# A change to a kernel

A Trainium2 kernel in raw Bass. Each change is traced through the code before it is run; then its result is given, and at the end why.

## The inputs

The reference program's inputs, by name, type and shape:

~~~text
x: float32 [4, 512, 512]
ctx_1024: float32 [4, 512, 256]
L0_xattn_Wq: float32 [128, 256]
L0_xattn_bq: float32 [128]
L0_xattn_Wk: float32 [128, 256]
L0_xattn_bk: float32 [128]
L0_ffn_w1: float32 [2048, 512]
L0_ffn_b1: float32 [2048]
L0_ffn_w2: float32 [512, 2048]
L0_ffn_b2: float32 [512]
~~~

## The kernel

This version passes the check below. Parts that the changes do not touch are left out, as marked.

~~~python
from contextlib import ExitStack
import concourse.bass as bass
from concourse import mybir
from concourse.alu_op_type import AluOpType as ALU
ACT = mybir.ActivationFunctionType
AX = mybir.AxisListType
F32 = mybir.dt.float32
F16 = mybir.dt.float16
U8 = mybir.dt.uint8
I32 = mybir.dt.int32
LN_SCALE = 2.0 ** 10
PROB_SCALE = 2.0 ** 15
HIDDEN_TOP = 2.0 ** 14
LN_EPS = 1e-5
QUANT_EPS = 1e-8
WARM_UP = 10
WARM_UP_2 = 4
ROUND = 1.5 * 2.0 ** 23
def xattn_ffn(nc, x, ctx_in, Wq, bq, Wk, bk, w1, b1, w2, b2, out):
    B, L, D = x.shape
    C = ctx_in.shape[2]
    H = Wq.shape[0]
    F = w1.shape[0]
    P = 128
    NT = L // P
    NC = C // P
    ND = D // P
    NF = F // P
    Q = 4
    R = P // Q
    NCH = 8
    WN = F * D // P
    CH = WN // NCH
    GROUPS = NF // 4
    EARLY = 2
    LAST = B - 1
    B1, W1, W2 = 0, 1, 2
    assert ctx_in.shape[1] == L and D == L and H == P and D == ND * P and B == 4
    with ExitStack() as stack:
        def sb(name, shape, dt=F32):
            return stack.enter_context(nc.sbuf_tensor(name, shape, dt))
        def sem(name):
            return stack.enter_context(nc.semaphore(name))
        x_sb = sb("x_sb", [P, B, NT, D])
        w1_raw = sb("w1_raw", [P, NF, D])
        w2_raw = sb("w2_raw", [P, ND, F])
        w1T = sb("w1T", [P, NF, ND, P], F16)
        x2T = sb("x2T", [P, 2, 2, 2, ND, L // 2], F16)
        gT_hi = sb("gT_hi", [P, NF, L], F16)
        gT_lo = sb("gT_lo", [P, NF, L], F16)
        xn = sb("xn", [P, NT, D])
        probs = sb("probs", [P, NT, D])
        x2n = sb("x2n", [P, NT, D])
        W_raw = x2n[:, 0:2, 0:C]
        W_columns = W_raw.rearrange("p s (i k) -> p s k i", k=NC)
        ctx_sb = sb("ctx_sb", [P, L // R, C // Q])
        ctxT = sb("ctxT", [P, NC, L])
        qkT = sb("qkT", [P, 2, L])
        WT = sb("WT", [P, 2, NC, H])
        abs_out = sb("abs_out", [P, CH], U8)
        b2_sb = sb("b2_sb", [P, D])
        ident = sb("ident", [P, P])
        ones = sb("ones", [P, P])
        b1_rows = ones[0:NF]
        b1_col = sb("b1_col", [P, NF])
        b1_abs = sb("b1_abs", [P, NF])
        bqk = sb("bqk", [P, 2])
        bound = sb("bound", [P, 1])
        h_scale = sb("h_scale", [P, 1])
# ... lines 70 to 91 left out
        ST = 2 * NT * D
# ... lines 93 to 96 left out
        N_TERNARY = 4
        def x2_stage(b):
            return lo_stage[:, 0] if b == 0 else w1_stage[:, b % 2]
        def xn_stage(b):
            return w2_stage[:, 0]
        def probs_stage(b):
            return w2_stage[:, 1]
        def stage_tile(stage, v, t):
            return stage[:, v].rearrange("p (j t m) -> p t j m", j=ND, t=NT)[:, t]
        def x2_stage_tile(b, v, t):
            return x2_stage(b)[:, v].rearrange("p (h j t m) -> p h t j m", h=2, j=ND, t=NT // 2)[:, t // 2, t % 2]
        def by_blocks(tile):
            return tile.rearrange("p (j m) -> p j m", j=ND)
        turned = [w1T[:].rearrange("p k j f -> p (k j f)"), gT_hi[:].rearrange("p k t -> p (k t)"),
                  w2_flat.bitcast(F16)[:, 2 * ST:4 * ST]]
        def turned_half(b, n):
            return turned[min(b, EARLY)][:, n * ST:(n + 1) * ST].rearrange("p (v j t) -> p v j t", v=2, j=ND)
        def xnT(b):
            return turned_half(b, 0)
        def probsT(b):
            return turned_half(b, 1)
        ps_t = [stack.enter_context(nc.psum_tensor(f"ps_t{i}", [P, L], F32)) for i in range(4)]
        ps_e = [stack.enter_context(nc.psum_tensor(f"ps_e{i}", [P, L], F32)) for i in range(4)]
        W_here, b1_here, bqk_here, ctx_here = sem("W_here"), sem("b1_here"), sem("bqk_here"), sem("ctx_here")
        x_here = [sem(f"x_here{b}") for b in range(B)]
        w_here = [[sem(f"w{m + 1}_here{h}") for h in range(2)] for m in range(2)]
        b2_here, out_done = sem("b2_here"), sem("out_done")
        w1T_here = [sem(f"w1T_here{c}") for c in range(NCH)]
        w2T_here = [sem(f"w2T_here{c}") for c in range(NCH)]
        x2T_here = [sem(f"x2T_here{b}") for b in range(B)]
        xnT_here = [sem(f"xnT_here{b}") for b in range(EARLY, B)]
        probsT_here = [sem(f"probsT_here{b}") for b in range(EARLY, B)]
        ident_zero, ident_done = sem("ident_zero"), sem("ident_done")
        rstd_done, xn_done = sem("rstd_done"), sem("xn_done")
        rstd2_done, x2n_done = sem("rstd2_done"), sem("x2n_done")
        scaled, rounded = sem("scaled"), sem("rounded")
        probs_done, b2_added = sem("probs_done"), sem("b2_added")
        WT_ready, b1T_ready, total_ready = sem("WT_ready"), sem("b1T_ready"), sem("total_ready")
        qk_ready, scores_ready = sem("qk_ready"), sem("scores_ready")
        xnT_ready, probsT_ready, attn_ready = sem("xnT_ready"), sem("probsT_ready"), sem("attn_ready")
        hidden_ready, y_ready = sem("hidden_ready"), sem("y_ready")
        WT_done, qkT_done, exp_done, abs_done = sem("WT_done"), sem("qkT_done"), sem("exp_done"), sem("abs_done")
        probsT_hi_done, xnT_hi_done = sem("probsT_hi_done"), sem("xnT_hi_done")
        x2_hi_done, xn_hi_done, probs_hi_done = sem("x2_hi_done"), sem("xn_hi_done"), sem("probs_hi_done")
        gelu_done, gT_hi_done = sem("gelu_done"), sem("gT_hi_done")
        zeros_done, ones_done = sem("zeros_done"), sem("ones_done")
        ln_step, ln2_step, minus_half_done = sem("ln_step"), sem("ln2_step"), sem("minus_half_done")
        xn0_read = sem("xn0_read")
        ctxT_ready, b1_col_done, b1_abs_done = sem("ctxT_ready"), sem("b1_col_done"), sem("b1_abs_done")
        stats_done, mv_done = sem("stats_done"), sem("mv_done")
        stats2_done, mv2_done = sem("stats2_done"), sem("mv2_done")
        max_done, inv_done, x2_done, y_done = sem("max_done"), sem("inv_done"), sem("x2_done"), sem("y_done")
        abs_row_done, total_read, inv_scale_done = sem("abs_row_done"), sem("total_read"), sem("inv_scale_done")
        tern_done = sem("tern_done")
        bound_step, h_scale_done = sem("bound_step"), sem("h_scale_done")
        x2_lo_done, xn_lo_done, probs_lo_done = sem("x2_lo_done"), sem("xn_lo_done"), sem("probs_lo_done")
        bank_read = [sem(f"bank_read{j}") for j in range(4)]
        N_PROBS0, N_XN1, N_PROBS1 = 0, 1, 2
        def n_hidden(b, g):
            return 3 + GROUPS * b + g
        def xn_bank(b, j):
            return ps_e[j] if b == 0 else ps_t[j]
        def qk_bank(b, s):
            return ps_t[s] if b in (1, EARLY) else ps_e[s]
        def scores_bank(b, t):
            return ps_e[t] if b <= EARLY else ps_e[t % 2]
        def chunk_source(m, c):
            if m == 0:
                return w1_flat[:, c * CH:(c + 1) * CH]
            return w2_raw[:, :, 2 * P * c:2 * P * (c + 1)]
        def chunk_whole(m, c):
            src = chunk_source(m, c)
            if m == 0:
                return src.bitcast(F16)[:, 0:CH]
            return src.bitcast(F16)[:, :, 0:2 * P]
        HALVES = (slice(0, D // 2), slice(D // 2, D))
        LAST_BANKS = (ps_e[3], ps_e[0])
        def y_bank(b, t):
            return ps_e[t] if b == 0 else ps_e[2 + t % 2]
        def attn_bank(b, t):
            return ps_e[t] if b < EARLY else ps_e[t % 2]
        x_tiles = x.rearrange("b (t p) d -> b p t d", p=P)
        ctx_view = ctx_in.rearrange("b (tb r) (q c) -> b q r tb c", r=R, q=Q)
        out_tiles = out.rearrange("b (t p) d -> b p t d", p=P)
        w_views = [w1.rearrange("(k p) d -> p k d", p=P), w2.rearrange("(j p) f -> p j f", p=P)]
        b1_view = b1.rearrange("(k c) -> k c", k=NF)
        raws = [w1_raw, w2_raw]
        block = stack.enter_context(nc.Block())
        @block.sync
        def _(sp):
            def load_ctx(b):
                if b:
                    sp.wait_ge(ctxT_ready, b)
                for q in range(Q):
                    sp.dma_start(ctx_sb[q * R:(q + 1) * R], ctx_view[b, q]).then_inc(ctx_here, 16)
            def load_x(b):
                sp.dma_start(x_sb[:, b], x_tiles[b]).then_inc(x_here[b], 16)
            def load_w(m, h):
                n = raws[m].shape[1] // 4
                for i in (2 * h, 2 * h + 1):
                    sp.dma_start(raws[m][:, i * n:(i + 1) * n, :], w_views[m][:, i * n:(i + 1) * n, :]).then_inc(w_here[m][h], 16)
            def turn(dst, stage, v, here):
                sp.dma_start_transpose(dst[:, v].rearrange("p j (t k) -> p (j t) k", t=NT), stage[:, v]).then_inc(here, 16)
            def turn_x2(b):
                if b >= 2:
                    sp.wait_ge(hidden_ready, NF * (b - 1))
                for v, done in enumerate((x2_hi_done, x2_lo_done)):
                    sp.wait_ge(done, NT * (b + 1))
                    sp.dma_start_transpose(x2T[:, b % 2, v].rearrange("p h j (t k) -> p (h j t) k", k=P),
                                           x2_stage(b)[:, v]).then_inc(x2T_here[b], 16)
            def turn_first_x2(h):
                for v, done in enumerate((x2_hi_done, x2_lo_done)):
                    sp.wait_ge(done, NT // 2 * (h + 1))
                    sp.dma_start_transpose(x2T[:, 0, v, h].rearrange("p j (t k) -> p (j t) k", k=P),
                                           x2_stage(0)[:, v, h * NT * D // 2:(h + 1) * NT * D // 2]).then_inc(x2T_here[0], 16)
            def turn_xn(b):
                if b > EARLY:
                    sp.wait_ge(attn_ready, NT * b)
                sp.wait_ge(xn_hi_done, NT * (b - EARLY + 1))
                turn(xnT(b), xn_stage(b), 0, xnT_here[b - EARLY])
                sp.wait_ge(xn_lo_done, NT * (b - EARLY + 1))
                turn(xnT(b), xn_stage(b), 1, xnT_here[b - EARLY])
            def turn_probs(b):
                sp.wait_ge(probs_hi_done, NT * (b - EARLY + 1))
                turn(probsT(b), probs_stage(b), 0, probsT_here[b - EARLY])
                sp.wait_ge(probs_lo_done, NT * (b - EARLY + 1))
                turn(probsT(b), probs_stage(b), 1, probsT_here[b - EARLY])
            def turn_w1(c):
                sp.wait_ge(tern_done, c + 1)
                sp.dma_start_transpose(w1T[:, 2 * c:2 * c + 2].rearrange("p k j f -> p (k j) f"),
                                       chunk_whole(0, c)).then_inc(w1T_here[c], 16)
            def turn_w2(c):
                if c == 0:
                    for n in range(NCH // 2):
                        sp.wait_ge(w1T_here[n], 16)
                sp.wait_ge(tern_done, NCH + c + 1)
                sp.dma_start_transpose(w2T[:, 2 * c:2 * c + 2].rearrange("p k (j e) -> p (k j) e", j=ND),
                                       w2_ternary[:, c % N_TERNARY]).then_inc(w2T_here[c], 16)
            def store(b, tiles=range(NT)):
                for t in tiles:
                    sp.wait_ge(y_done, NT * b + t + 1)
                    sp.dma_start(out_tiles[b, :, t], x_sb[:, b, t]).then_inc(out_done, 16)
            load_ctx(0)
            load_x(0)
            sp.dma_start(bqk[:, 0:1], bq.rearrange("(p a) -> p a", a=1)).then_inc(bqk_here, 16)
            sp.dma_start(bqk[:, 1:2], bk.rearrange("(p a) -> p a", a=1)).then_inc(bqk_here, 16)
            load_ctx(1)
            load_x(1)
            load_w(0, 0)
            load_w(0, 1)
            load_w(1, 0)
            load_w(1, 1)
            load_ctx(2)
            sp.dma_start(b2_sb[:], b2.rearrange("(a d) -> a d", a=1).to_broadcast([P, D])).then_inc(b2_here, 16)
            load_x(2)
            load_x(3)
            turn_first_x2(0)
            turn_w1(0)
            turn_first_x2(1)
# ... lines 256 to 271 left out
            for n, columns in enumerate(HALVES):
                sp.wait_ge(y_done, NT * B + n)
                sp.dma_start(out_tiles[LAST, :, NT - 1, columns], x_sb[:, LAST, NT - 1, columns]).then_inc(out_done, 16)
            sp.wait_ge(out_done, 16 * (B * NT + 1))
        @block.gpsimd
        def _(pool):
            def inverse_std(c, ve, r, step, n, done):
                pool.wait_ge(step, 2 * n + 2)
                nc.gpsimd.tensor_tensor(r[:, c], ve[:, c], minus_half[:, c], ALU.pow).then_inc(done, 1)
                pool.wait_ge(done, n + 1)
            def layernorm(b):
                inverse_std(slice(0, NT), var_eps, rstd, ln_step, b, rstd_done)
                if 0 < b <= EARLY:
                    pool.wait_ge(xnT_ready, ND * b)
                elif b > EARLY:
                    pool.wait_ge(xn_hi_done, NT * (b - EARLY))
                    pool.wait_ge(xn_lo_done, NT * (b - EARLY))
                for t in range(NT):
                    nc.gpsimd.tensor_scalar(xn[:, t], x_sb[:, b, t], neg_mean[:, t:t + 1], rstd[:, t:t + 1],
                                            ALU.add, ALU.mult).then_inc(xn_done, 1)
            def layernorm2(b, tiles=range(NT), step=None):
                inverse_std(slice(tiles[0], tiles[-1] + 1), var_eps2, rstd2, ln2_step, b + 1 if step is None else step,
                            rstd2_done)
                if b:
                    pool.wait_ge(x2_hi_done, NT * b)
                    pool.wait_ge(x2_lo_done, NT * b)
                else:
                    pool.wait_ge(WT_ready, 1)
                for t in tiles:
                    nc.gpsimd.tensor_scalar(x2n[:, t], x_sb[:, b, t], neg_mean2[:, t:t + 1], rstd2[:, t:t + 1],
                                            ALU.add, ALU.mult).then_inc(x2n_done, 1)
            def normalise_probs(b):
                for t in range(NT):
                    pool.wait_ge(inv_done, NT * b + t + 1)
                    nc.gpsimd.tensor_scalar(probs[:, t], probs[:, t], row_inv[:, t:t + 1], PROB_SCALE,
                                            ALU.mult, ALU.mult).then_inc(probs_done, 1)
            def add_b2(b):
                if b == 0:
                    pool.wait_ge(b2_here, 16)
                for t in range(NT):
                    pool.wait_ge(x2n_done, NT * b + t + 1)
                    nc.gpsimd.tensor_tensor(x_sb[:, b, t], x_sb[:, b, t], b2_sb[:], ALU.add).then_inc(b2_added, 1)
            def round_weights(m):
                pool.wait_ge(inv_scale_done, m + 1)
                for c in range(NCH):
                    src = chunk_source(m, c)
                    nc.gpsimd.tensor_scalar(src, src, inv_scale[:, m:m + 1], ROUND, ALU.mult,
                                            ALU.add).then_inc(scaled, 1)
                    pool.wait_ge(scaled, NCH * m + c + 1)
                    nc.gpsimd.tensor_scalar(chunk_whole(m, c), src, -ROUND, 1.0, ALU.add,
                                            ALU.mult).then_inc(rounded, 1)
            nc.gpsimd.memset(ident[:], 0.0).then_inc(ident_zero, 1)
            pool.wait_ge(ident_zero, 1)
            nc.gpsimd.affine_select(out=ident[:], in_=ident[:], compare_op=ALU.not_equal, fill=1.0, base=0,
# ... lines 326 to 336 left out
            layernorm2(1)
            layernorm(2)
            normalise_probs(2)
            add_b2(1)
            layernorm2(2)
            layernorm(3)
            normalise_probs(3)
            add_b2(2)
            layernorm2(3)
            add_b2(3)
        @block.tensor
        def _(pe):
            def warm_up(times):
                for _ in range(times):
                    nc.tensor.matmul(ps_e[0][:], gT_lo[:, 0, 0:P], gT_lo[:, 0], start=True, stop=True)
            def project(b, free):
                pe.wait_ge(ctxT_ready, b + 1)
                for s in range(2):
                    free(s)
                    for k in range(NC):
                        mm = nc.tensor.matmul(qk_bank(b, s)[:], WT[:, s, k], ctxT[:, k], start=(k == 0),
                                              stop=(k == NC - 1))
                    mm.then_inc(qk_ready, 1)
            def scores(b, tiles, free):
                pe.wait_ge(qkT_done, 2 * b + 2)
                for t in tiles:
                    free(t)
                    nc.tensor.matmul(scores_bank(b, t)[:], qkT[:, 0, t * P:(t + 1) * P], qkT[:, 1], start=True,
                                     stop=True).then_inc(scores_ready, 1)
            def turn_xn(b):
                pe.wait_ge(xn_done, NT * b + NT)
                for j in range(ND):
                    if b:
                        pe.wait_ge(bank_read[j], N_XN1)
                    else:
                        pe.wait_ge(exp_done, j + 1)
                    for t in range(NT):
                        mm = nc.tensor.transpose(xn_bank(b, j)[:, t * P:(t + 1) * P], xn[:, t, j * P:(j + 1) * P], ident[:])
                    mm.then_inc(xnT_ready, 1)
            def turn_probs(b):
                pe.wait_ge(probs_done, NT * b + NT)
                for j in range(NT):
                    if b:
                        pe.wait_ge(bank_read[j], N_PROBS1)
                    elif j < 2:
                        pe.wait_ge(qkT_done, 2 + j + 1)
                    elif j == 3:
                        pe.wait_ge(total_read, B1 + 1)
                    for t in range(NT):
                        mm = nc.tensor.transpose(ps_t[j][:, t * P:(t + 1) * P], probs[:, t, j * P:(j + 1) * P], ident[:])
                    mm.then_inc(probsT_ready, 1)
            def total(m, bank):
                pe.wait_ge(ones_done, 1)
                pe.wait_ge(abs_row_done, m + 1)
                nc.tensor.matmul(bank[:, 0:1], ones[:], abs_row[:, m:m + 1], start=True, stop=True).then_inc(total_ready, 1)
            def attend(b, free, tiles):
                for t in tiles:
                    free(t)
                    for n, (u, v) in enumerate(((0, 0), (1, 0), (0, 1))):
                        for j in range(NT):
                            if t == 0 and b < EARLY:
# ... lines 398 to 405 left out
                                if n == 2:
                                    pe.wait_ge(bank_read[j], (N_PROBS1 if b else N_PROBS0) + 1)
                            if t == 0 and b >= EARLY and n == 0 and j == 0:
                                pe.wait_ge(xnT_here[b - EARLY], 32)
                                pe.wait_ge(probsT_here[b - EARLY], 32)
                            mm = nc.tensor.matmul(attn_bank(b, t)[:], xnT(b)[:, u, j, t * P:(t + 1) * P],
                                                  probsT(b)[:, v, j], start=(n == 0 and j == 0),
                                                  stop=(n == 2 and j == NT - 1))
                    mm.then_inc(attn_ready, 1)
            def hidden(b, g):
                if g == 0:
                    pe.wait_ge(x2T_here[b], 32 if b else 64)
                for t in range(4):
                    if b == 0 and t % 2 == 0:
# ... lines 420 to 424 left out
                    for v in range(2):
                        for j in range(ND):
                            mm = nc.tensor.matmul(ps_t[t][:], w1T[:, k, j], x2T[:, b % 2, v, :, j],
                                                  start=(v == 0 and j == 0), stop=(v == 1 and j == ND - 1))
                    mm.then_inc(hidden_ready, 1)
            def first_output():
                for k in range(NF):
# ... lines 432 to 434 left out
                    for t in range(NT):
                        if k == 0:
                            pe.wait_ge(exp_done, NT * EARLY + t + 1)
                        for part in (gT_hi, gT_lo):
                            mm = nc.tensor.matmul(y_bank(0, t)[:], part[:, k, t * P:(t + 1) * P], w2T[:, k],
                                                  start=(k == 0 and part is gT_hi), stop=(k == NF - 1 and part is gT_lo))
                        if k == NF - 1:
                            mm.then_inc(y_ready, 1)
            def output(b, t):
                pe.wait_ge(y_done, NT * b + t - 1)
                for k in range(NF):
                    if t == 0:
                        pe.wait_ge(bank_read[k % 4], n_hidden(b, k // 4) + 1)
                    for part in (gT_hi, gT_lo):
                        mm = nc.tensor.matmul(y_bank(b, t)[:], part[:, k, t * P:(t + 1) * P], w2T[:, k],
                                              start=(k == 0 and part is gT_hi), stop=(k == NF - 1 and part is gT_lo))
                mm.then_inc(y_ready, 1)
            def last_output(half, columns):
                for k in range(NF):
                    for part in (gT_hi, gT_lo):
                        mm = nc.tensor.matmul(LAST_BANKS[half][:, columns], part[:, k, (NT - 1) * P:NT * P],
                                              w2T[:, k, columns], start=(k == 0 and part is gT_hi),
                                              stop=(k == NF - 1 and part is gT_lo))
                mm.then_inc(y_ready, 1)
            pe.wait_ge(zeros_done, 1)
            warm_up(WARM_UP)
            pe.wait_ge(ident_done, 1)
            pe.wait_ge(W_here, 16 * 2)
            for s in range(2):
                for k in range(NC):
                    mm = nc.tensor.transpose(ps_e[2][:, (2 * s + k) * P:(2 * s + k + 1) * P],
                                             W_columns[:, s, k], ident[:])
            mm.then_inc(WT_ready, 1)
            pe.wait_ge(b1_here, 16)
            nc.tensor.transpose(ps_e[3][:, 0:NF], b1_rows[:], ident[0:NF, 0:NF]).then_inc(b1T_ready, 1)
            warm_up(WARM_UP_2)
            pe.wait_ge(WT_done, 1)
            project(0, lambda s: None)
            total(B1, ps_t[3])
            def free(t):
                if t == 3:
                    pe.wait_ge(b1_col_done, 1)
            scores(0, range(NT), free)
            project(1, lambda k: None)
            turn_xn(0)
            turn_probs(0)
            scores(1, range(NT), lambda t: pe.wait_ge(xn0_read, t + 1))
            turn_xn(1)
            attend(0, lambda t: pe.wait_ge(exp_done, NT + t + 1), [0, 1])
            turn_probs(1)
            attend(0, lambda t: pe.wait_ge(exp_done, NT + t + 1), [2, 3])
            pe.wait_ge(bank_read[3], N_PROBS1 + 1)
            total(W1, ps_t[3])
            attend(1, lambda t: pe.wait_ge(x2_done, t + 1), range(3))
            project(2, lambda s: pe.wait_ge(bank_read[s], N_PROBS1 + 1))
            attend(1, lambda t: pe.wait_ge(x2_done, t + 1), [3])
            pe.wait_ge(total_read, W1 + 1)
            total(W2, ps_t[3])
            scores(2, range(NT), lambda t: pe.wait_ge(x2_done, NT + t + 1))
            def scores_free(b):
                def free(t):
                    if t >= 2:
                        pe.wait_ge(exp_done, NT * b + t - 1)
                return free
            def attend_free(b):
                def free(t):
                    if b == EARLY and t < 2:
                        pe.wait_ge(y_done, t + 1)
                    elif t < 2:
                        pe.wait_ge(exp_done, NT * b + t + 3)
                    else:
                        pe.wait_ge(x2_done, NT * b + t - 1)
                return free
# ... lines 508 to 510 left out
            for b in (1, 2):
# ... lines 512 to 519 left out
                if b == 1:
                    project(3, lambda s: pe.wait_ge(x2_done, NT * 2 + s + 3))
                    output(b, 0)
                    scores(3, (0, 1), scores_free(3))
# ... lines 524 to 530 left out
            for g in range(GROUPS):
                hidden(LAST, g)
            for t in range(NT - 1):
                output(LAST, t)
            for half, columns in enumerate(HALVES):
                if half == 0:
                    pe.wait_ge(y_done, NT * LAST + 2)
                else:
                    pe.wait_ge(x2_done, NT * B)
                last_output(half, columns)
        @block.scalar
        def _(act):
            def copy_qk(b):
                for s in range(2):
                    act.wait_ge(qk_ready, 2 * b + s + 1)
                    nc.scalar.activation(qkT[:, s], qk_bank(b, s)[:], ACT.Identity,
                                         bias=bqk[:, s:s + 1]).then_inc(qkT_done, 1)
            def exps(b, tiles=range(NT)):
                for t in tiles:
                    act.wait_ge(max_done, NT * b + t + 1)
                    nc.scalar.activation(probs[:, t], scores_bank(b, t)[:], ACT.Exp, bias=row_max[:, t:t + 1],
                                         accum_out=row_sum[:, t:t + 1]).then_inc(exp_done, 1)
            def high_turned_probs(b):
                for j in range(NT):
                    act.wait_ge(probsT_ready, NT * b + j + 1)
                    nc.scalar.copy(probsT(b)[:, 0, j], ps_t[j][:]).then_inc(probsT_hi_done, 1)
            def high_turned_xn(b):
                for j in range(ND):
                    act.wait_ge(xnT_ready, ND * b + j + 1)
                    nc.scalar.copy(xnT(b)[:, 0, j], xn_bank(b, j)[:]).then_inc(xnT_hi_done, 1)
            def high_x2(b, tiles=range(NT)):
                if b == 1:
                    act.wait_ge(w1T_here[6], 16)
                    act.wait_ge(w1T_here[7], 16)
                elif b == 2:
                    for n in range(N_TERNARY):
                        act.wait_ge(w2T_here[NCH - 1 - n], 16)
                elif b == 3:
                    act.wait_ge(x2T_here[1], 32)
                for t in tiles:
                    act.wait_ge(x2n_done, NT * b + t + 1)
                    nc.scalar.copy(x2_stage_tile(b, 0, t), by_blocks(x2n[:, t])).then_inc(x2_hi_done, 1)
            def high_xn(b):
                if b == EARLY:
                    act.wait_ge(tern_done, 2 * NCH)
                else:
                    act.wait_ge(xnT_here[0], 32)
                    act.wait_ge(probsT_here[0], 32)
                for t in range(NT):
                    act.wait_ge(xn_done, NT * b + t + 1)
                    nc.scalar.copy(stage_tile(xn_stage(b), 0, t), by_blocks(xn[:, t])).then_inc(xn_hi_done, 1)
            def high_probs(b):
                for t in range(NT):
                    act.wait_ge(probs_done, NT * b + t + 1)
                    nc.scalar.copy(stage_tile(probs_stage(b), 0, t), by_blocks(probs[:, t])).then_inc(probs_hi_done, 1)
            def sum_abs(m, chunks):
                flat = raws[m][:].rearrange("p a b -> p (a b)")
                for c in chunks:
                    if c % (NCH // 2) == 0:
                        act.wait_ge(w_here[m][c // (NCH // 2)], 16 * 2)
                    if m or c:
                        act.wait_ge(abs_done, NCH * m + c)
                    nc.scalar.activation(abs_out[:], flat[:, c * CH:(c + 1) * CH], ACT.Abs,
                                         accum_out=abs_sum[:, m, c:c + 1]).then_inc(abs_done, 1)
            def gelus(b, g):
                for pair in range(2):
                    for t in (2 * pair, 2 * pair + 1):
                        k = 4 * g + t
                        act.wait_ge(hidden_ready, NF * b + k + 1)
                        nc.scalar.activation(ps_t[t][:], ps_t[t][:], ACT.Gelu, scale=1.0 / LN_SCALE,
                                             bias=b1_col[:, k:k + 1]).then_inc(gelu_done, 1)
                    for t in (2 * pair, 2 * pair + 1):
                        k = 4 * g + t
                        act.wait_ge(gelu_done, NF * b + k + 1)
                        nc.scalar.activation(gT_hi[:, k], ps_t[t][:], ACT.Identity,
                                             scale=h_scale[:, 0:1]).then_inc(gT_hi_done, 1)
            act.dma_start(W_raw[:, 0, :], Wq).then_inc(W_here, 16)
            act.dma_start(W_raw[:, 1, :], Wk).then_inc(W_here, 16)
            act.dma_start(b1_rows[:], b1_view).then_inc(b1_here, 16)
            act.wait_ge(WT_ready, 1)
            nc.scalar.copy(WT[:].rearrange("p s k h -> p (s k h)"), ps_e[2][:]).then_inc(WT_done, 1)
            act.wait_ge(bqk_here, 16 * 2)
            copy_qk(0)
            exps(0)
            copy_qk(1)
            high_turned_xn(0)
            high_turned_probs(0)
            sum_abs(0, (0, 1))
            exps(1)
            high_turned_xn(1)
            sum_abs(0, (2, 3, 4, 5))
            high_turned_probs(1)
            sum_abs(0, (6, 7))
            high_x2(0, (0, 1))
            sum_abs(1, (0, 1, 2))
# ... lines 626 to 629 left out
            exps(2)
            act.wait_ge(h_scale_done, 1)
            for g in range(GROUPS):
                gelus(0, g)
# ... lines 634 to 639 left out
            high_x2(2)
            exps(3, (0, 1))
            high_xn(3)
            exps(3, (2, 3))
            high_probs(3)
            for g in range(GROUPS):
                gelus(2, g)
            high_x2(3)
            for g in range(GROUPS):
                gelus(3, g)
        @block.vector
        def _(dve):
            def turn_ctx(b):
                dve.wait_ge(ctx_here, 16 * Q * (b + 1))
                if b:
                    dve.wait_ge(qk_ready, 2 * b)
                nc.vector.transpose(ctxT[:].rearrange("p k (tb r) -> p tb k r", r=R),
                                    ctx_sb[:].rearrange("p tb (c k) -> p tb k c", c=R)).then_inc(ctxT_ready, 1)
            def low_turned_probs(b, tiles=range(NT)):
                for j in tiles:
                    dve.wait_ge(probsT_hi_done, NT * b + j + 1)
                    nc.vector.tensor_tensor(probsT(b)[:, 1, j], ps_t[j][:], probsT(b)[:, 0, j],
                                            ALU.subtract).then_inc(bank_read[j], 1)
            def low_turned_xn(b):
                for j in range(ND):
                    dve.wait_ge(xnT_hi_done, ND * b + j + 1)
                    nc.vector.tensor_tensor(xnT(b)[:, 1, j], xn_bank(b, j)[:], xnT(b)[:, 0, j],
                                            ALU.subtract).then_inc(bank_read[j] if b else xn0_read, 1)
            def low_x2(b, tiles=range(NT)):
                if b == 3:
                    dve.wait_ge(x2T_here[1], 32)
                for t in tiles:
                    dve.wait_ge(x2_hi_done, NT * b + t + 1)
                    nc.vector.tensor_tensor(x2_stage_tile(b, 1, t), by_blocks(x2n[:, t]),
                                            x2_stage_tile(b, 0, t), ALU.subtract).then_inc(x2_lo_done, 1)
            def low_xn(b):
                if b > EARLY:
                    dve.wait_ge(xnT_here[0], 32)
                    dve.wait_ge(probsT_here[0], 32)
                for t in range(NT):
                    dve.wait_ge(xn_hi_done, NT * (b - EARLY) + t + 1)
                    nc.vector.tensor_tensor(stage_tile(xn_stage(b), 1, t), by_blocks(xn[:, t]),
                                            stage_tile(xn_stage(b), 0, t), ALU.subtract).then_inc(xn_lo_done, 1)
            def low_probs(b):
                for t in range(NT):
                    dve.wait_ge(probs_hi_done, NT * (b - EARLY) + t + 1)
                    nc.vector.tensor_tensor(stage_tile(probs_stage(b), 1, t), by_blocks(probs[:, t]),
                                            stage_tile(probs_stage(b), 0, t), ALU.subtract).then_inc(probs_lo_done, 1)
            def maximum(b, t):
                dve.wait_ge(scores_ready, NT * b + t + 1)
                nc.vector.tensor_reduce(row_max[:, t:t + 1], scores_bank(b, t)[:], AX.X, ALU.max,
                                        negate=True).then_inc(max_done, 1)
            def inverse(b, t):
                dve.wait_ge(exp_done, NT * b + t + 1)
                nc.vector.reciprocal(row_inv[:, t:t + 1], row_sum[:, t:t + 1]).then_inc(inv_done, 1)
            def scaled_moments(c, mv_t, ve, nm, step):
                nc.vector.tensor_scalar(ve[:, c], mv_t[:, c, 1], LN_EPS, LN_SCALE ** -2, ALU.add, ALU.mult).then_inc(step, 1)
                nc.vector.tensor_scalar(nm[:, c], mv_t[:, c, 0], -1.0, None, ALU.mult).then_inc(step, 1)
            def moments(b):
                dve.wait_ge(x_here[b], 16)
                for t in range(NT):
                    nc.vector.bn_stats(stats[:, t], x_sb[:, b, t]).then_inc(stats_done, 1)
                for t in range(NT):
                    dve.wait_ge(stats_done, NT * b + t + 1)
                    nc.vector.bn_aggr(mv[:, t], stats[:, t]).then_inc(mv_done, 1)
                if b:
                    dve.wait_ge(xn_done, NT * b)
                dve.wait_ge(mv_done, NT * (b + 1))
                scaled_moments(slice(0, NT), mv, var_eps, neg_mean, ln_step)
            def residual(b, t):
                dve.wait_ge(attn_ready, NT * b + t + 1)
                nc.vector.scalar_tensor_tensor(out=x_sb[:, b, t], in0=attn_bank(b, t)[:],
                                               scalar=1.0 / (LN_SCALE * PROB_SCALE), in1=x_sb[:, b, t],
                                               op0=ALU.mult, op1=ALU.add).then_inc(x2_done, 1)
            def moments2(b, t):
                dve.wait_ge(x2_done, NT * b + t + 1)
                nc.vector.bn_stats(stats2[:, t], x_sb[:, b, t]).then_inc(stats2_done, 1)
            def aggregate2(b, tiles=range(NT)):
                for t in tiles:
                    dve.wait_ge(stats2_done, NT * b + t + 1)
                    nc.vector.bn_aggr(mv2[:, t], stats2[:, t]).then_inc(mv2_done, 1)
                c = slice(tiles[0], tiles[-1] + 1)
                if b:
                    dve.wait_ge(x2n_done, NT * b)
                dve.wait_ge(mv2_done, NT * b + c.stop)
                scaled_moments(c, mv2, var_eps2, neg_mean2, ln2_step)
            def abs_rows(m):
                dve.wait_ge(abs_done, NCH * m)
                nc.vector.tensor_reduce(abs_row[:, m:m + 1], abs_sum[:, m - 1], AX.X, ALU.add).then_inc(abs_row_done, 1)
            def quantiser_scale(m, bank):
                dve.wait_ge(total_ready, m + 1)
                nc.vector.tensor_scalar(scale[:, m - 1:m], bank[:, 0:1], 1.0 / (F * D), QUANT_EPS,
                                        ALU.mult, ALU.max).then_inc(total_read, 1)
                dve.wait_ge(total_read, m + 1)
                nc.vector.reciprocal(inv_scale[:, m - 1:m], scale[:, m - 1:m]).then_inc(inv_scale_done, 1)
            def b1_columns():
                dve.wait_ge(b1T_ready, 1)
                nc.vector.tensor_copy(b1_col[:], ps_e[3][:, 0:NF]).then_inc(b1_col_done, 1)
                nc.vector.memset(ones[:], 1.0).then_inc(ones_done, 1)
                dve.wait_ge(b1_col_done, 1)
                nc.vector.tensor_scalar(b1_abs[:].bitcast(I32), b1_col[:].bitcast(I32), 0x7FFFFFFF, None,
                                        ALU.bitwise_and).then_inc(b1_abs_done, 1)
                dve.wait_ge(b1_abs_done, 1)
                nc.vector.tensor_reduce(abs_row[:, B1:B1 + 1], b1_abs[:], AX.X, ALU.add).then_inc(abs_row_done, 1)
            def scale_gelu():
                dve.wait_ge(total_ready, B1 + 1)
                nc.vector.tensor_scalar(bound[:], ps_t[3][:, 0:1], float(D + 1), None, ALU.add).then_inc(total_read, 1)
                dve.wait_ge(total_read, B1 + 1)
                nc.vector.tensor_scalar(bound[:].bitcast(I32), bound[:].bitcast(I32), 0x7F800000, None,
                                        ALU.bitwise_and).then_inc(bound_step, 1)
                dve.wait_ge(bound_step, 1)
                nc.vector.tensor_scalar(h_unscale[:], bound[:], 1.0 / HIDDEN_TOP, None, ALU.mult).then_inc(bound_step, 1)
                dve.wait_ge(bound_step, 2)
                nc.vector.reciprocal(h_scale[:], h_unscale[:]).then_inc(h_scale_done, 1)
# ... lines 754 to 768 left out
            def low_gelus(b, tiles):
                for k in tiles:
                    t = k % 4
                    dve.wait_ge(gT_hi_done, NF * b + k + 1)
                    nc.vector.scalar_tensor_tensor(out=gT_lo[:, k], in0=ps_t[t][:], scalar=h_scale[:, 0:1],
                                                   in1=gT_hi[:, k], op0=ALU.mult, op1=ALU.subtract).then_inc(bank_read[t], 1)
            def result(b, t):
                dve.wait_ge(y_ready, NT * b + t + 1)
                dve.wait_ge(b2_added, NT * b + t + 1)
                nc.vector.scalar_tensor_tensor(out=x_sb[:, b, t], in0=y_bank(b, t)[:],
                                               scalar=h_unscale[:, 0:1], in1=x_sb[:, b, t],
                                               op0=ALU.mult, op1=ALU.add).then_inc(y_done, 1)
            nc.vector.memset(gT_lo[:, 0], 0.0).then_inc(zeros_done, 1)
            nc.vector.memset(minus_half[:], -0.5).then_inc(minus_half_done, 1)
            turn_ctx(0)
            b1_columns()
            moments(0)
            turn_ctx(1)
            scale_gelu()
            maximum(0, 0)
            maximum(0, 1)
            maximum(0, 2)
            inverse(0, 0)
            maximum(0, 3)
            for t in range(1, NT):
                inverse(0, t)
            moments(1)
# ... lines 796 to 925 left out
_INS = ["x", "ctx_1024", "L0_xattn_Wq", "L0_xattn_bq", "L0_xattn_Wk", "L0_xattn_bk",
        "L0_ffn_w1", "L0_ffn_b1", "L0_ffn_w2", "L0_ffn_b2"]
def kernel(**inputs):
# ... lines 929 to 933 left out
    for name in _INS:
        a = np.ascontiguousarray(inputs[name])
        arrays[f"in_{name}"] = a
        args.append(nc.dram_tensor(f"in_{name}", a.shape, mybir.dt.from_np(a.dtype), kind="ExternalInput").ap())
    shape = arrays["in_x"].shape
    out = nc.dram_tensor("out", shape, F32, kind="ExternalOutput").ap()
# ... lines 940 to 943 left out
~~~

## The check

Each version is built for the chip and then run in the instruction-level simulator with its race detector on. The run must end, and the outputs must be finite and agree with the reference within bounds. A version can fail by a data race, a semaphore race, a deadlock, NaN or inf, wrong values, a read of memory that it has not written, or a refusal by the build. The simulator fills memory that was never written with NaN and refuses most reads of bytes that still belong to an earlier tile.

## Change 1, to the kernel above

~~~diff
--- before.py
+++ after.py
@@ -14,7 +14,6 @@
 LN_EPS = 1e-5
 QUANT_EPS = 1e-8
 WARM_UP = 10
-WARM_UP_2 = 4
 ROUND = 1.5 * 2.0 ** 23
 def xattn_ffn(nc, x, ctx_in, Wq, bq, Wk, bk, w1, b1, w2, b2, out):
     B, L, D = x.shape
@@ -54,6 +53,8 @@
         W_raw = x2n[:, 0:2, 0:C]
         W_columns = W_raw.rearrange("p s (i k) -> p s k i", k=NC)
         ctx_sb = sb("ctx_sb", [P, L // R, C // Q])
+        ctx0_rows = ctx_sb[:].rearrange("p a b -> p (a b)").rearrange("p (t c) -> p t c", t=NT)
+        ctx0_columns = ctx0_rows.rearrange("p t (i k) -> p t k i", k=NC)
         ctxT = sb("ctxT", [P, NC, L])
         qkT = sb("qkT", [P, 2, L])
         WT = sb("WT", [P, 2, NC, H])
@@ -118,6 +119,7 @@
         ps_t = [stack.enter_context(nc.psum_tensor(f"ps_t{i}", [P, L], F32)) for i in range(4)]
         ps_e = [stack.enter_context(nc.psum_tensor(f"ps_e{i}", [P, L], F32)) for i in range(4)]
         W_here, b1_here, bqk_here, ctx_here = sem("W_here"), sem("b1_here"), sem("bqk_here"), sem("ctx_here")
+        ctx0_here = [sem(f"ctx0_here{h}") for h in range(2)]
         x_here = [sem(f"x_here{b}") for b in range(B)]
         w_here = [[sem(f"w{m + 1}_here{h}") for h in range(2)] for m in range(2)]
         b2_here, out_done = sem("b2_here"), sem("out_done")
@@ -132,6 +134,7 @@
         scaled, rounded = sem("scaled"), sem("rounded")
         probs_done, b2_added = sem("probs_done"), sem("b2_added")
         WT_ready, b1T_ready, total_ready = sem("WT_ready"), sem("b1T_ready"), sem("total_ready")
+        ctx0T_ready = sem("ctx0T_ready")
         qk_ready, scores_ready = sem("qk_ready"), sem("scores_ready")
         xnT_ready, probsT_ready, attn_ready = sem("xnT_ready"), sem("probsT_ready"), sem("attn_ready")
         hidden_ready, y_ready = sem("hidden_ready"), sem("y_ready")
@@ -142,6 +145,7 @@
         zeros_done, ones_done = sem("zeros_done"), sem("ones_done")
         ln_step, ln2_step, minus_half_done = sem("ln_step"), sem("ln2_step"), sem("minus_half_done")
         xn0_read = sem("xn0_read")
+        ctx0T_done = sem("ctx0T_done")
         ctxT_ready, b1_col_done, b1_abs_done = sem("ctxT_ready"), sem("b1_col_done"), sem("b1_abs_done")
         stats_done, mv_done = sem("stats_done"), sem("mv_done")
         stats2_done, mv2_done = sem("stats2_done"), sem("mv2_done")
@@ -184,9 +188,12 @@
         block = stack.enter_context(nc.Block())
         @block.sync
         def _(sp):
+            def load_ctx0():
+                rows = ctx_in[0].rearrange("(t p) c -> p t c", p=P)
+                for h in range(2):
+                    sp.dma_start(ctx0_rows[:, 2 * h:2 * h + 2], rows[:, 2 * h:2 * h + 2]).then_inc(ctx0_here[h], 16)
             def load_ctx(b):
-                if b:
-                    sp.wait_ge(ctxT_ready, b)
+                sp.wait_ge(ctxT_ready, b)
                 for q in range(Q):
                     sp.dma_start(ctx_sb[q * R:(q + 1) * R], ctx_view[b, q]).then_inc(ctx_here, 16)
             def load_x(b):
@@ -236,10 +243,10 @@
                 for t in tiles:
                     sp.wait_ge(y_done, NT * b + t + 1)
                     sp.dma_start(out_tiles[b, :, t], x_sb[:, b, t]).then_inc(out_done, 16)
-            load_ctx(0)
-            load_x(0)
+            load_ctx0()
             sp.dma_start(bqk[:, 0:1], bq.rearrange("(p a) -> p a", a=1)).then_inc(bqk_here, 16)
             sp.dma_start(bqk[:, 1:2], bk.rearrange("(p a) -> p a", a=1)).then_inc(bqk_here, 16)
+            load_x(0)
             load_ctx(1)
             load_x(1)
             load_w(0, 0)
@@ -346,9 +353,22 @@
             add_b2(3)
         @block.tensor
         def _(pe):
-            def warm_up(times):
-                for _ in range(times):
-                    nc.tensor.matmul(ps_e[0][:], gT_lo[:, 0, 0:P], gT_lo[:, 0], start=True, stop=True)
+            def first_projection():
+                for h in range(2):
+                    pe.wait_ge(ctx0_here[h], 16)
+                    for k in range(NC):
+                        for t in (2 * h, 2 * h + 1):
+                            mm = nc.tensor.transpose(ps_t[k][:, t * P:(t + 1) * P], ctx0_columns[:, t, k], ident[:])
+                        if h == 1:
+                            mm.then_inc(ctx0T_ready, 1)
+                pe.wait_ge(WT_done, 1)
+                pe.wait_ge(ctx0T_done, 1)
+                for s in (1, 0):
+                    nc.tensor.matmul(qk_bank(0, s)[:], WT[:, s, 0], ctxT[:, 0], start=True, stop=False)
+                pe.wait_ge(ctxT_ready, 1)
+                for s in (1, 0):
+                    nc.tensor.matmul(qk_bank(0, s)[:], WT[:, s, 1], ctxT[:, 1], start=False,
+                                     stop=True).then_inc(qk_ready, 1)
             def project(b, free):
                 pe.wait_ge(ctxT_ready, b + 1)
                 for s in range(2):
@@ -358,7 +378,7 @@
                                               stop=(k == NC - 1))
                     mm.then_inc(qk_ready, 1)
             def scores(b, tiles, free):
-                pe.wait_ge(qkT_done, 2 * b + 2)
+                pe.wait_ge(qkT_done, 2 * b + 3 if b else 2)
                 for t in tiles:
                     free(t)
                     nc.tensor.matmul(scores_bank(b, t)[:], qkT[:, 0, t * P:(t + 1) * P], qkT[:, 1], start=True,
@@ -379,7 +399,7 @@
                     if b:
                         pe.wait_ge(bank_read[j], N_PROBS1)
                     elif j < 2:
-                        pe.wait_ge(qkT_done, 2 + j + 1)
+                        pe.wait_ge(qkT_done, 3 + j + 1)
                     elif j == 3:
                         pe.wait_ge(total_read, B1 + 1)
                     for t in range(NT):
@@ -457,7 +477,8 @@
                                               stop=(k == NF - 1 and part is gT_lo))
                 mm.then_inc(y_ready, 1)
             pe.wait_ge(zeros_done, 1)
-            warm_up(WARM_UP)
+            for _ in range(WARM_UP):
+                nc.tensor.matmul(ps_e[0][:], gT_lo[:, 0, 0:P], gT_lo[:, 0], start=True, stop=True)
             pe.wait_ge(ident_done, 1)
             pe.wait_ge(W_here, 16 * 2)
             for s in range(2):
@@ -465,16 +486,16 @@
                     mm = nc.tensor.transpose(ps_e[2][:, (2 * s + k) * P:(2 * s + k + 1) * P],
                                              W_columns[:, s, k], ident[:])
             mm.then_inc(WT_ready, 1)
+            first_projection()
             pe.wait_ge(b1_here, 16)
             nc.tensor.transpose(ps_e[3][:, 0:NF], b1_rows[:], ident[0:NF, 0:NF]).then_inc(b1T_ready, 1)
-            warm_up(WARM_UP_2)
-            pe.wait_ge(WT_done, 1)
-            project(0, lambda s: None)
-            total(B1, ps_t[3])
             def free(t):
-                if t == 3:
+                if t == 1:
+                    pe.wait_ge(qkT_done, 3)
+                elif t == 3:
                     pe.wait_ge(b1_col_done, 1)
             scores(0, range(NT), free)
+            total(B1, ps_t[3])
             project(1, lambda k: None)
             turn_xn(0)
             turn_probs(0)
@@ -540,6 +561,11 @@
                 last_output(half, columns)
         @block.scalar
         def _(act):
+            def copy_first_qk():
+                for s, columns, n in ((1, slice(0, L), 1), (0, slice(0, P), 2), (0, slice(P, L), 2)):
+                    act.wait_ge(qk_ready, n)
+                    nc.scalar.activation(qkT[:, s, columns], qk_bank(0, s)[:, columns], ACT.Identity,
+                                         bias=bqk[:, s:s + 1]).then_inc(qkT_done, 1)
             def copy_qk(b):
                 for s in range(2):
                     act.wait_ge(qk_ready, 2 * b + s + 1)
@@ -610,7 +636,7 @@
             act.wait_ge(WT_ready, 1)
             nc.scalar.copy(WT[:].rearrange("p s k h -> p (s k h)"), ps_e[2][:]).then_inc(WT_done, 1)
             act.wait_ge(bqk_here, 16 * 2)
-            copy_qk(0)
+            copy_first_qk()
             exps(0)
             copy_qk(1)
             high_turned_xn(0)
@@ -649,10 +675,13 @@
                 gelus(3, g)
         @block.vector
         def _(dve):
+            def copy_turned_ctx0():
+                for k, done in enumerate((ctx0T_done, ctxT_ready)):
+                    dve.wait_ge(ctx0T_ready, k + 1)
+                    nc.vector.tensor_copy(ctxT[:, k], ps_t[k][:]).then_inc(done, 1)
             def turn_ctx(b):
-                dve.wait_ge(ctx_here, 16 * Q * (b + 1))
-                if b:
-                    dve.wait_ge(qk_ready, 2 * b)
+                dve.wait_ge(ctx_here, 16 * Q * b)
+                dve.wait_ge(qk_ready, 2 * b)
                 nc.vector.transpose(ctxT[:].rearrange("p k (tb r) -> p tb k r", r=R),
                                     ctx_sb[:].rearrange("p tb (c k) -> p tb k c", c=R)).then_inc(ctxT_ready, 1)
             def low_turned_probs(b, tiles=range(NT)):
@@ -780,7 +809,7 @@
                                                op0=ALU.mult, op1=ALU.add).then_inc(y_done, 1)
             nc.vector.memset(gT_lo[:, 0], 0.0).then_inc(zeros_done, 1)
             nc.vector.memset(minus_half[:], -0.5).then_inc(minus_half_done, 1)
-            turn_ctx(0)
+            copy_turned_ctx0()
             b1_columns()
             moments(0)
             turn_ctx(1)
~~~

### Trace

1. The diff, in order.
 - `WARM_UP_2` goes.
 - `ctx0_rows` and `ctx0_columns` are new views of `ctx_sb`.
 - Semaphores `ctx0_here[0..1]`, `ctx0T_ready`, `ctx0T_done` are added.
 - SP: `load_ctx0` replaces `load_ctx(0)`; `load_ctx` always waits on `ctxT_ready`; `load_x(0)` moves after the `bqk` loads.
 - PE: `first_projection` replaces `project(0)` and uses `ps_t[0..1]` and `ps_e[0..1]`.
 - PE: `scores` and `turn_probs` change `qkT_done` thresholds; `free` gains a case `t == 1`; `total(B1)` moves after `scores(0)`; the second warm-up goes.
 - ACT: `copy_first_qk` makes three copies where `copy_qk(0)` made two.
 - DVE: `copy_turned_ctx0` replaces `turn_ctx(0)`; the `turn_ctx` counts change.

2. Shapes of the views. The WT copy fills one 512-column bank with 2·NC·H columns, so NC = 2 and C = 256. `ctx_sb` holds 16 × 64 = 1024 elements per partition, and `ctx0_rows` cuts these into 4 × 256. Column c = 2i + k goes to row i of block k. `W_columns` uses the same `(i k) -> k i`. `turn_ctx` for later batches puts column 64q + 2c + k at partition 32q + c, again i = 32q + c. The contraction order agrees.

3. Who writes `ctx_sb` before the first read? `ctx0_here[h]` receives 16 from exactly one DMA, which covers tiles 2h and 2h+1. PE waits for 16 on each h and then transposes t = 0, 1 or 2, 3. Those are the bytes loaded. `ident_done` is waited on earlier on PE.

4. Reuse of `ctx_sb` by `load_ctx(1)`. It waits `ctxT_ready >= 1`, raised by the DVE copy for k = 1, which itself waits `ctx0T_ready >= 2`. That count is raised by the last transpose of h = 1, k = 1, and the TensorE page of the Trainium skill states that matmuls complete in program order. All reads of batch 0 are therefore finished. `turn_ctx(1)` waits `ctx_here >= 64`: four DMAs from `load_ctx(1)` give 64. For b = 2 it is 128, and `load_ctx(2)` waits `ctxT_ready >= 2`, raised by `turn_ctx(1)`.

5. Banks `ps_t[0]` and `ps_t[1]`. The increment at h = 1, k = 0 follows all four transposes into `ps_t[0]`, so DVE reads it while PE writes only `ps_t[1]`. `project(1)` writes both banks after `ctxT_ready >= 2`, which comes from a DVE instruction that follows both copies. No overlap.

6. The projection. `ctx0T_done` covers `ctxT[:, 0]`, `ctxT_ready >= 1` covers `ctxT[:, 1]`, and `WT_done` covers `WT`. The two open groups sit in different banks, `qk_bank(0, 1)` = `ps_e[1]` and `qk_bank(0, 0)` = `ps_e[0]`, each with one `start=True`, so neither clears the other's bits. `qk_ready` becomes 1 for s = 1 and 2 for s = 0. `copy_first_qk` waits 1 for s = 1 and 2 for both pieces of s = 0. These match.

7. Counts of `qkT_done`. Batch 0 now gives 3, batch 1 gives 4 and 5, batch 2 gives 7, batch 3 gives 9. `scores(b)` waits 2b + 3, so 5, 7, 9. `turn_probs(0)` waits 4 and 5 for `ps_t[0]` and `ps_t[1]`, which are the banks of `copy_qk(1)`. The offset is carried through.

8. Operands of `scores(0)`. At `qkT_done >= 2` the copies done are `qkT[:, 1]` whole and `qkT[:, 0, 0:P]`. Tile t = 0 reads exactly these. Tile t = 1 waits for 3, and tiles 2 and 3 follow it on PE. The SBUF operands are ready.

9. Output banks of `scores(0)`. The bank is `return ps_e[t] if b <= EARLY else ps_e[t % 2]`, so t = 0 writes all 512 columns of `ps_e[0]` with `start=True`. Who still reads `ps_e[0]`? The third trip of `copy_first_qk` is `(0, slice(P, L), 2)`, and it reads `qk_bank(0, 0)[:, P:L]`. `qk_bank` gives `ps_t[s]` only for b in (1, EARLY), so for b = 0, s = 0 this is `ps_e[0]`.

10. Does anything order that read before the write? On PE the path is: `first_projection` ends, wait `b1_here`, transpose into `ps_e[3]`, wait `qkT_done >= 2`, then `free(0)`, which does nothing because the only cases are t = 1 and t = 3, then the matmul into `ps_e[0]`. The value 2 is raised by the second copy, columns 0 to 127. The third copy is the next ACT instruction and raises 3. The b1 wait concerns a DMA issued before the copies and says nothing about them. The wait for 3 stands only before t = 1, after the matmul of t = 0 has been issued.
 So the PE write of columns 128 to 511 of `ps_e[0]` is unordered with the ACT read of the same columns. In the replaced code, 2 meant both whole copies were done, which covered this bank. The PSUM page of the Trainium skill says that a TensorE write and a ScalarE read on one bank × quadrant at once is a collision, disjoint columns included. Here even the bytes overlap.

11. Remaining places.
 - t = 1 writes `ps_e[1]`, read by the first copy, covered by `qkT_done >= 3`.
 - t = 2 writes `ps_e[2]`, read by the WT copy, covered by `WT_done`.
 - t = 3 writes `ps_e[3]`, covered by `b1_col_done`.
 - `total(B1, ps_t[3])` after `scores(0)`: DVE sits in `turn_ctx(1)` and then `scale_gelu`, and `scores(0)` waits for no maximum, so no cycle forms. `total_read` is still raised before `turn_probs(0)` needs it at j = 3.
 - `b1_columns` on DVE waits `b1T_ready`, and of DVE's work PE needs before that transpose only the first memset (`zeros_done`) and `copy_turned_ctx0`, which both precede `b1_columns` on DVE. This order holds.

12. Weighing. Semaphore counts, first reads and operands close. The pair in step 10 is met early: the third ACT copy starts about when PE is released, and no wait separates the two on any schedule. The race detector is expected to report it on `ps_e[0]` before any value is compared. Overwritten scores in place of q would also give wrong values, but later. The forecast is a data race.

Verdict before the run: it fails with a data race (chance of passing: 4 in 100).

### Result

The version failed with a data race.

~~~text
PsumBankConflict: PSUM bank conflict (core 0): PE WRITE(ps_e0) and the earlier Activation READ(ps_e0) both use PSUM bank 4, partitions 0-31, and nothing orders them: the earlier instruction is Activation instruction #7 and engine PE is only synchronized with Activation instructions through #6.
Prior Instruction I-2045 : ACT Activation wait:S[qk_ready]>=2 out=[dt.float32@qkT_set+128:[[1024, 128], [1, 384]]] in=[dt.float32@ps_e0_set+128:[[512, 128], [1, 384]], dt.float32@bqk_set:[[2, 128], [1, 1]], 1, 0] func=ActivationFunctionType.Identity  update:S[qkT_done]++1
Current Instruction I-427 :  PE Matmult wait:S[qkT_done]>=2 out=[dt.float32@ps_e0_set:[[512, 128], [1, 512]]] in=[dt.float32@qkT_set+512:[[1024, 128], [1, 512]], dt.float32@qkT_set:[[1024, 128], [1, 128]]] start_tensor_calc=True stop_tensor_calc=True tile_size=(128, 128) tile_position=(0, 0)  update:S[scores_ready]++1
~~~

## Trying a fix

Steps 9 and 10 found this: Activation #7 is the third trip of `copy_first_qk`, reading `ps_e0` columns 128 to 511 and raising `qkT_done` to 3, while the Matmult of tile 0 writes all 512 columns of that bank after only `qkT_done` >= 2, hence "only synchronized through #6".

~~~diff
--- before.py
+++ after.py
@@ -162,4 +162,6 @@
             return ps_e[j] if b == 0 else ps_t[j]
         def qk_bank(b, s):
+            if b == 0 and s == 0:
+                return ps_t[2]
             return ps_t[s] if b in (1, EARLY) else ps_e[s]
         def scores_bank(b, t):
~~~

The projection of s = 0 now lands in `ps_t[2]`, so tile 0 writes `ps_e[0]`, which ACT no longer reads, and the early start survives. The next printed writer of `ps_t[2]` is `turn_probs(0)` at j = 2, after PE has waited for `qkT_done` 3 and 4. No count or allocation changes. Tile 1 still waits for 3 before `ps_e[1]`. The remaining risk is a left-out line or a hidden second fault; a pass is likely. Chance of passing: 91 in 100.

The patched version passed the check.

The run confirms that the moved bank closes the race and that no second fault the check can see lies behind it; the patched version was not run on a chip. The patch cures the fault, adds no wait and gives up nothing of the change. The forecast's "which ACT no longer reads" holds only for the projection: `exps(0)` still reads `ps_e[0]`, later, behind `max_done`.

## Why change 1 failed

The rule is the one that step 10 takes from the PSUM page of the Trainium skill: a TensorE write and a ScalarE read of one bank and quadrant must be ordered. Before the change, the count of 2 came after both whole copies of `copy_qk(0)`, and that protected the bank. A run on a chip could go wrong too, where the two accesses overlap in time: that page reports collisions with wrong data. This was not run on a chip.

The trace in hindsight. Step 10 decided it, using step 9's bank match; both hold. Counts recomputed: `qkT_done` 3, then 5, 7, 9 against `2 * b + 3`; `ctx_here` 64 and 128. The doubts closed in steps 2 to 8 and 11 stayed closed: the patched version keeps those lines, apart from the bank of batch 0 for s = 0, and it passes. Step 12's remark that wrong values would follow was not tested, because the run stopped at the race. Step 7's counts 7 and 9 assume calls of `copy_qk(2)` and `copy_qk(3)` that likely stand in left-out lines; steps 9 and 10 rest on printed lines alone.

To carry over. When a copy out of PSUM is split so that a consumer can start on the first piece, check that the consumer's own output bank is not the bank that the remaining piece still reads. The semaphore count that frees the operand need not free the bank.
